# A change to a kernel

A Trainium2 kernel in raw Bass. Each change is traced through the code before it is run; then its result is given, and at the end why.

## The inputs

The reference program's inputs, by name, type and shape:

~~~text
x: float32 [3125, 64]
src: int32 [53125]
dst: int32 [53125]
edge_type_8: int32 [53125]
edge_weight: float32 [53125]
L0_gnn_weight_r: float32 [8, 64, 64]
L1_gnn_W_attn: float32 [64, 128]
L1_gnn_b_attn: float32 [64]
L1_gnn_w_out: float32 [64]
L2_gnn_Wxz: float32 [3, 64, 64]
L2_gnn_bxz: float32 [64]
L2_gnn_Whz: float32 [3, 64, 64]
L2_gnn_bhz: float32 [64]
L2_gnn_Wxr: float32 [3, 64, 64]
L2_gnn_bxr: float32 [64]
L2_gnn_Whr: float32 [3, 64, 64]
L2_gnn_bhr: float32 [64]
L2_gnn_Wxh: float32 [3, 64, 64]
L2_gnn_bxh: float32 [64]
L2_gnn_Whh: float32 [3, 64, 64]
L2_gnn_bhh: float32 [64]
L3_gnn_weight: float32 [64, 64]
L3_gnn_bias: float32 [64]
~~~

## The kernel

This version passes the check below. Parts that the changes do not touch are left out, as marked.

~~~python
from contextlib import ExitStack
import concourse.bass as bass
from concourse import mybir
from concourse.alu_op_type import AluOpType as ALU
F32, I32, BF16, I16 = mybir.dt.float32, mybir.dt.int32, mybir.dt.bfloat16, mybir.dt.int16
ACT = mybir.ActivationFunctionType
AX = mybir.AxisListType
PE_ENGINE = mybir.EngineType.PE
def gnn_kernel(nc, ins, out):
    P = 128
    N, D = ins["x"].shape
    E = ins["src"].shape[0]
    R = ins["L0_gnn_weight_r"].shape[0]
    NB = -(-N // P)
    NFULL = N // P
    NREST = N - NFULL * P
    T = -(-E // P)
    H = 8
    IT = T // (2 * H)
    assert IT * 2 * H == T and N < NB * P
    TC = -(-T // P)
    TL = T - (TC - 1) * P
# ... lines 23 to 31 stand in the diff
    CELLS = NODES * EXT
    DUMP = CELLS + (1 << 14)
    PAIRS = DUMP + T * P
    ZERO_STEPS = NB
    VB = N // P
# ... lines 37 to 42 left out
    MAIN = VB * P // BANK
# ... lines 44 to 46 left out
    GT = 4
    NG = -(-NB // GT)
# ... lines 49 to 57 left out
    with ctx:
        def sb(name, shape, dt=F32):
            return ctx.enter_context(nc.sbuf_tensor(name, shape, dt))
        def ps(name, shape, dt=F32):
            return ctx.enter_context(nc.psum_tensor(name, shape, dt))
        def sem(name):
            return ctx.enter_context(nc.semaphore(name))
        relation_rows = nc.dram_tensor("relation_rows", [NB * P, R * D], F32).ap()
        attention_rows = nc.dram_tensor("attention_rows", [NB * P, 2 * D], F32).ap()
# ... lines 67 to 70 left out
        def carve(mem, at, shape, dt=F32):
            n = 1
            for x in shape:
                n *= x
            words = n // 2 if dt in (BF16, I16) else n
            view = mem[:, at:at + words]
            view = view if dt == F32 else view.bitcast(dt)
# ... lines 78 to 84 stand in the diff
        tile_block, at = carve(big, at, [T])
        tile_ends, at = carve(big, at, [2, T])
        raw_dst, at = carve(big, at, [TC, P], I32)
        raw_src, at = carve(big, at, [TC, P], I32)
        raw_type, at = carve(big, at, [TC, P], I32)
        raw_weight, at = carve(big, at, [TC, P])
        src_hi_i, at = carve(big, at, [TC, P], I32)
        src_lo_i, at = carve(big, at, [TC, P], I32)
# ... lines 93 to 95 left out
        for _ in range(6):
# ... lines 97 to 99 left out
        local_bf, at = carve(big, at, [TC, P], BF16)
        idx_rel, at = carve(big, at, [T], I32)
        col_hi, at = carve(big, at, [T])
        col_lo, at = carve(big, at, [T])
        col_key, at = carve(big, at, [T])
        dump_at, at = carve(big, at, [T])
        dup_right, at = carve(big, at, [T, 7], BF16)
        degree_parts = dup_right[:, :, 0:3]
        w_rel, at = carve(big, at, [R, D])
        assert at <= T * D
        key_ring, eq = [], []
        at = 0
        for h in range(2):
            view, at = carve(big, at, [H * P])
            key_ring.append(view)
            view, at = carve(big, at, [H, P], BF16)
            eq.append(view)
        dup_seen, at = carve(big, at, [T + 2 * H, 4])
# ... lines 118 to 126 stand in the diff
        carried, at = carve(big, at, [EB - VB, NODES], BF16)
        Tx1, at = carve(big, at, [NB, D])
        assert at <= end
        support, at = carve(big, end, [EB, D])
        assert at <= T * D
        idx_src = sb("idx_src", [P, T], I32)
        col_local = sb("col_local", [P, T])
# ... lines 134 to 139 left out
        weight_e = score
# ... lines 141 to 160 left out
        dup_mask = sb("dup_mask", [P, 4])
# ... lines 162 to 165 left out
        ident = sb("ident", [P, P])
# ... lines 167 to 173 stand in the diff
        w_attn = sb("w_attn", [D, 2 * D])
        w_attn_t = sb("w_attn_t", [D, 2, D])
        b_attn = sb("b_attn", [P, D])
# ... lines 177 to 183 left out
        X = sb("X", [P, NB, D])
        Hn = sb("Hn", [P, NB, D])
        stat = [sb(f"stat{i}", [P, NB, 1]) for i in range(6)]
# ... lines 187 to 190 left out
        stage_mem = sb("stage_mem", [P, NB * 2 * D])
        stage = stage_mem[:, :].rearrange("p (b c) -> p b c", b=NB)
        xc, at = carve(stage_mem, 0, [NB, D])
        sq, _ = carve(stage_mem, at, [NB, D])
        shifted, at = carve(stage_mem, 0, [T])
        shift, at = carve(stage_mem, at, [T])
# ... lines 197 to 236 stand in the diff
        h_stack, at = carve(rings, at, [NODES])
        ext_t, _ = carve(rings, at, [BANK])
        ext_rest, at = carve(rings, at + BANK, [EB - VB, D])
# ... lines 240 to 254 stand in the diff
        raw_loaded = sem("raw_loaded")
# ... lines 256 to 274 left out
        mm_taken = [sem(f"mm_taken{k}") for k in range(4)]
        table_staged = sem("table_staged")
        passes = ["rel", "att"]
        table_stored = {k: sem(f"table_stored_{k}") for k in [*passes, "gcn"]}
        idx_copied = {k: sem(f"idx_copied_{k}") for k in passes}
        gathered = {k: [sem(f"gathered_{k}{h}") for h in range(2)] for k in passes}
        FREED = 2 * IT + 2
# ... lines 282 to 299 stand in the diff
        cells_turned = sem("cells_turned")
# ... lines 301 to 315 left out
        Tx1_ready = sem("Tx1_ready")
# ... lines 317 to 328 stand in the diff
        edge_vals_ready = sem("edge_vals_ready")
# ... lines 330 to 333 left out
        max_turned = sem("max_turned")
# ... lines 335 to 337 left out
        gates_done = sem("gates_done")
# ... lines 339 to 345 stand in the diff
        def nodes_of(i):
            if i == MAIN:
# ... lines 348 to 502 left out
        def _(pool):
# ... lines 504 to 516 left out
            pool.memset(zeros[:, :], 0.0).then_inc(consts_ready, 1)
            pool.iota(ext_col[:, :, 0], [[P, TC]], base=N - 1, channel_multiplier=1,
                      allow_small_or_imprecise_dtypes=True).then_inc(consts_ready, 1)
            pool.iota(lane_i[:, :], [[0, 4]], base=0, channel_multiplier=1).then_inc(consts_ready, 1)
            pool.iota(group_at[:, :], [[1, 4]], base=0, channel_multiplier=0).then_inc(consts_ready, 1)
            pool.iota(dump_at, [[P, T]], base=DUMP, channel_multiplier=1,
                      allow_small_or_imprecise_dtypes=True).then_inc(consts_ready, 1)
# ... lines 524 to 542 stand in the diff
                            ).then_inc(gathered[key][h], 16)
            def scatter(first, end):
                for t in range(first, end):
                    done = scattered[t // H % 2]
                    if t % H == 0 and t >= 2 * H:
                        pool.wait_ge(done, 16 * H * (t // (2 * H)))
# ... lines 549 to 561 stand in the diff
            pool.iota(node_at[:, VB * P:NODES], [[1, NODES - VB * P]], base=VB * P, channel_multiplier=0
                      ).then_inc(node_at_ready, 1)
            pool.wait_ge(table_stored["gcn"], 16)
# ... lines 565 to 569 left out
        def _(act):
            def std(k):
                act.wait_ge(var_ready, k + 1)
                act.activation(stat[3][:, :, :], stat[2][:, :, :], ACT.Sqrt).then_inc(std_ready, 1)
            def take_turned(s, to):
                for g in range(NG):
# ... lines 576 to 578 left out
                    act.activation(to[:, g * GT * P:g * GT * P + w], work[n % 2][0:D, 0:w], ACT.Copy
# ... lines 580 to 607 stand in the diff
                               banks[MAIN].rearrange("p (q b c) -> p q b c", q=QUADS, c=32), ACT.Copy).then_inc(ext_t_ready, 1)
            def take_extra(n, half):
                for g in range(NG):
                    w = min(GT, NB - g * GT) * P
                    act.wait_ge(extra_done, n + g + 1)
                    act.activation(h_stack[half * D:(half + 1) * D, g * GT * P:g * GT * P + w],
                                   work[3][half * D:(half + 1) * D, 0:w], ACT.Copy).then_inc(extra_taken, 1)
            def take_banks(k):
                for i in range(0, MAIN + 1, 2):
                    act.wait_ge(sums_done, k * (MAIN - 1) + (i + 1 if i < MAIN else 1))
                    act.activation(nodes_of(i), bank_cells(i), ACT.Copy).then_inc(bank_by_act, 1)
            std(0)
            for g in range(-(-PAIRED // GT)):
                w = min(GT, PAIRED - g * GT) * P
                act.wait_ge(pair_turned, g + 1)
                act.activation(hT_pair[:, g * GT * P:g * GT * P + w], work[g % 2][:, 0:w], ACT.Copy).then_inc(pair_taken, 1)
            for b in range(NB):
# ... lines 625 to 636 stand in the diff
            def attention_step(it, last):
                for h in range(2):
                    act.wait_ge(gathered["att"][h], (it + 1) * (16 * H))
                    if not last:
                        copy_indices(idx_src, it + 1, h, idx_copied["att"])
                    act.activation(edge_rows[:, bass.ds(it * (2 * H) + h * H, H), 0:D], rows2[h][:, :, D:2 * D],
                                   ACT.Copy).then_inc(rows_kept, 1)
                    act.wait_ge(bank_read, it * 2 + h + 3)
                    act.activation(msg[h][:, :, :], msg[h][:, :, :], ACT.Tanh).then_inc(tanh_ready, 1)
            with act.Fori(0, IT - 1) as it:
                attention_step(it, False)
# ... lines 648 to 654 stand in the diff
            take_banks(0)
# ... lines 656 to 668 left out
        def _(pe):
# ... lines 670 to 679 left out
            def clear(bank):
# ... lines 681 to 717 stand in the diff
                              ).then_inc(slot_free[key], 1)
                with pe.Fori(0, IT) as it:
                    for h in range(2):
                        _, at = nc.values_load_multi_w_load_instructions(
                            block_at[0:1, bass.ds(it * (2 * H) + h * H, H)], engines=[PE_ENGINE],
                            min_val=0, max_val=NB - 1,
                            skip_runtime_bounds_check_because="a node's block, below NB")
# ... lines 725 to 738 stand in the diff
                return pe.matmul(bank[half * D:(half + 1) * D, 0:w], rows_, cells, start=False, stop=False,
                                 skip_group_check=True)
# ... lines 741 to 846 left out
            for i in range(2):
                t = pe.transpose(work[3][0:D, i * D:(i + 1) * D], w_attn[:, i * D:(i + 1) * D], ident[0:D, 0:D])
# ... lines 849 to 859 stand in the diff
                    pe.wait_ge(mm_taken[1], g - 1)
                for b in range(g * GT, min((g + 1) * GT, NB)):
                    c = (b - g * GT) * P
# ... lines 863 to 869 stand in the diff
            for c in range(TC):
# ... lines 871 to 881 left out
            for i in range(2):
                for c in range(TC):
                    k = P if c < TC - 1 else TL
                    t = pe.matmul(work[1][0:k, i * TC + c:i * TC + c + 1], carries[0:1, i, c * P:c * P + k],
                                  ident[0:1, 0:1], start=True, stop=True)
            t.then_inc(carries_turned, 1)
            pe.wait_ge(max_ready, 1)
            for c in range(TC):
                k = P if c < TC - 1 else TL
# ... lines 891 to 899 stand in the diff
                turn_extra(6, Tx1, 1, 1 + NG + 1, b)
                g = b - 6 - NG
                if 0 <= g < NG:
                    pe.wait_ge(extra_taken, 1 + NG + 1 + NG + g)
                    for x in range(g * GT, min((g + 1) * GT, NB)):
                        c = (x - g * GT) * P
                        m = pe.matmul(work[3][:, c:c + 2 * D], h_stack[:, x * P:(x + 1) * P],
                                      w_stack[:, :, :].rearrange("d g f -> d (g f)"), start=True, stop=True,
                                      skip_group_check=True)
# ... lines 909 to 959 left out
        def _(dve):
            steps = [0]
            def then(ins):
                steps[0] += 1
                ins.then_inc(vec, 1)
                dve.wait_ge(vec, steps[0])
            def per_node(a):
                return a[:, :, :].to_broadcast([P, NB, D])
            def layernorm(k, sqrt_no):
# ... lines 969 to 973 left out
                dve.tensor_scalar(stat[2][:, :, :], stat[0][:, :, :], 1.0 / D, EPS, ALU.mult, ALU.add).then_inc(var_ready, 1)
                dve.wait_ge(std_ready, sqrt_no)
# ... lines 976 to 987 stand in the diff
                for w in range(2):
                    o = dve.tensor_scalar(onehot_t[h][:, w, :], local_ring[h][:, :], iota_part[:, w:w + 1], None,
# ... lines 990 to 1062 stand in the diff
                then(dve.tensor_tensor(rest, v, three[:, :, 0:1], ALU.subtract))
                then(dve.tensor_copy(three[:, :, 1:2], rest))
                then(dve.tensor_tensor(three[:, :, 2:3], rest, three[:, :, 1:2], ALU.subtract))
            def indices(key, out):
                then(dve.tensor_tensor(key_off, key, dump_at, ALU.subtract))
                then(dve.scalar_tensor_tensor(key_off, seen, 2.0, key_off, ALU.is_lt, ALU.mult))
                dve.tensor_tensor(out[:, :], key_off, dump_at, ALU.add).then_inc(idx_ready, 1)
# ... lines 1070 to 1152 left out
            dve.wait_ge(attn_w_turned, 1)
# ... lines 1154 to 1179 stand in the diff
            dve.tensor_tensor(stat[2][:, :, :], stat[0][:, :, :], stat[4][:, :, :], ALU.add).then_inc(var_ready, 1)
# ... lines 1181 to 1187 left out
            for g in range(NG):
                bs = slice(g * GT, min((g + 1) * GT, NB))
                n = bs.stop - bs.start
# ... lines 1191 to 1202 stand in the diff
            dve.sem_inc(rows_free["att"], 2)
            dve.sem_inc(bank_read, 2)
# ... lines 1205 to 1217 left out
                    dve.sem_inc(rows_free["att"], 1)
# ... lines 1219 to 1257 left out
                    then(dve.tensor_tensor(V[0:rows_, cs, e], V[0:rows_, cs, e], carry_cols[0:rows_, i, cs], ALU.max))
            then(scans())
            dve.tensor_tensor(flat(prefix), flat(prefix), flat(suffix), ALU.max).then_inc(max_ready, 1)
            dve.wait_ge(max_turned, 1)
# ... lines 1262 to 1276 stand in the diff
            dve.tensor_tensor(T_rows, Hn[:, :, :], per_node(dis), ALU.mult).then_inc(rows_scaled, 1)
            then(dve.tensor_tensor(bias_cheb[:, :, :], b_cheb[:, 0, :, :], b_cheb[:, 1, :, :], ALU.add))
# ... lines 1279 to 1286 left out
            for g in range(NG):
                bs = slice(g * GT, min((g + 1) * GT, NB))
# ... lines 1289 to 1349 left out
    shape = inputs["x"].shape
# ... lines 1351 to 1354 left out
~~~

## The check

Each version is built for the chip and then run in the instruction-level simulator with its race detector on. The run must end, and the outputs must be finite and agree with the reference within bounds. A version can fail by a data race, a semaphore race, a deadlock, NaN or inf, wrong values, a read of memory that it has not written, or a refusal by the build. The simulator fills memory that was never written with NaN and refuses most reads of bytes that still belong to an earlier tile.

## Change 1, to the kernel above

~~~diff
--- before.py
+++ after.py
@@ -23,9 +23,8 @@
     EFULL = E // P
     EREST = E - EFULL * P
     BANK = 512
-    ACC_BANKS = -(-(NB + 1) * D // BANK)
-    COUNTS = ACC_BANKS * BANK - 4 * (NB + 1)
-    assert COUNTS >= (NB + 1) * D
+    D1 = D + 1
+    PER_BANK = BANK // D1
     EB = -(-(N + T - 1) // P)
     EXT = EB * P
     NODES = NB * P
@@ -78,7 +77,7 @@
             if len(shape) == 2:
                 view = view.rearrange("p (a b) -> p a b", a=shape[0])
             return view, at + words
-        big = sb("big", [P, T * D])
+        big = sb("big", [P, T * D1])
         edge_rows = big[:, :].rearrange("p (t c) -> p t c", t=T)
         relation_stage, at = carve(big, 0, [NB, R * D])
         hT_pair, at = carve(big, at, [PAIRED * P])
@@ -118,9 +117,7 @@
         seen, at = carve(big, at, [T])
         key_off, at = carve(big, at, [T])
         assert at <= NB * R * D
-        pd, _ = carve(big, NB * R * D, [NB, D])
-        pd_rest, _ = carve(big, NB * R * D + NB * D, [NB, D])
-        hT_att, _ = carve(big, NB * R * D + 2 * NB * D, [NODES])
+        hT_att, _ = carve(big, NB * R * D, [NODES])
         hT_att = hT_att[0:D]
         slot_mem, at = carve(big, 0, [SLOTS, SLOT])
         turned_cells, end = carve(big, at, [TURNS, SLOT])
@@ -167,7 +164,6 @@
         iota_wide, _ = carve(big, 0, [2 * P])
         iota_row = sb("iota_row", [P, NB + 1])
         iota_bf = sb("iota_bf", [P, 2 * P], BF16)
-        ones_bf = sb("ones_bf", [P, 1], BF16)
         iota_part = sb("iota_part", [P, NB])
         zeros = sb("zeros", [P, BANK], BF16)
         fold_ident = sb("fold_ident", [P, D])
@@ -197,40 +193,39 @@
         expo, at = carve(stage_mem, at, [T])
         carry_f, at = carve(stage_mem, at, [2, T])
         carry_b, at = carve(stage_mem, at, [2, T])
-        count_parts, _ = carve(stage_mem, 3 * T, [T, 3], BF16)
-        weight_rest, _ = carve(stage_mem, 5 * T, [T, 1])
         degree_rest, _ = carve(stage_mem, 0, [T, 1])
         assert at <= NB * 2 * D
         carries = sb("carries", [1, 2, T])
         carry_cols = sb("carry_cols", [P, 2, TC])
         idx_ring = [sb(f"idx_ring{h}", [P, H], I32) for h in range(2)]
-        HOT, ROW, PART = H * (P + P // 2 + 2 * NB), H * 2 * D, H * 3 * D // 2
-        RINGS = 2 * (HOT + ROW + PART + 2 * H * D)
+        HOT, ROW = H * (2 * P + P // 2 + 2 * NB), H * 2 * D
+        RINGS = 2 * (HOT + ROW + 2 * H * D)
         rings = sb("rings", [P, RINGS])
         hot_ring = [rings[:, h * HOT:(h + 1) * HOT] for h in range(2)]
         row_ring = [rings[:, 2 * HOT + h * ROW:2 * HOT + (h + 1) * ROW] for h in range(2)]
-        part_ring = [rings[:, 2 * (HOT + ROW) + h * PART:2 * (HOT + ROW) + (h + 1) * PART] for h in range(2)]
         rows2 = [carve(row_ring[h], 0, [H, 2 * D])[0] for h in range(2)]
-        rows = [carve(row_ring[h], 0, [H, D])[0] for h in range(2)]
+        rows = [rows2[h][:, :, 0:D1] for h in range(2)]
         msg = [carve(rings, RINGS - (h + 1) * H * D, [H, D])[0] for h in range(2)]
         rest = [carve(rings, RINGS - (h + 3) * H * D, [H, D])[0] for h in range(2)]
-        parts = [carve(part_ring[h], 0, [H, 3 * D], BF16)[0] for h in range(2)]
         onehot, onehot_lo, onehot_hi, hi_parts = [], [], [], []
         onehot_t, local_ring = [], []
         for h in range(2):
             at = 0
-            for kept, shape in ((onehot, [H, 2 * P]), (onehot_lo, [H, P]), (onehot_hi, [H, NB]), (hi_parts, [H, 3 * NB])):
+            view, at = carve(hot_ring[h], at, [H, 2 * P])
+            onehot.append(view)
+            for kept, shape in ((onehot_lo, [H, P]), (onehot_hi, [H, NB]), (hi_parts, [H, 3 * NB])):
                 view, at = carve(hot_ring[h], at, shape, BF16)
                 kept.append(view)
             view, at = carve(hot_ring[h], 0, [H * P], BF16)
             local_ring.append(view)
-            view, at = carve(hot_ring[h], at, [2, H * P], BF16)
+            view, at = carve(hot_ring[h], at, [2, H * P])
             onehot_t.append(view)
+            assert at <= HOT
         V, at = carve(hot_ring[0], 0, [TC, P])
         prefix, at = carve(hot_ring[0], at, [TC, P])
         suffix, at = carve(hot_ring[1], 0, [TC, P])
-        attend_mem = sb("attend_mem", [P, (NB + 1) * 3 * D // 2])
-        attend_dst, _ = carve(attend_mem, 0, [NB + 1, 3 * D], BF16)
+        attend_mem = sb("attend_mem", [P, (NB + 1) * D])
+        attend_dst, _ = carve(attend_mem, 0, [NB + 1, D])
         T_rows, _ = carve(attend_mem, 0, [NB, D])
         sums_t, at = carve(rings, 0, [NODES])
         node_at, _ = carve(rings, 0, [NODES], I16)
@@ -240,15 +235,14 @@
         ext_parts, at = carve(rings, at, [EB - VB, 3 * D], BF16)
         assert at <= RINGS
         above = sb("above", [P, 1])
-        acc = ps("acc", [P, ACC_BANKS * BANK])
-        work = [ps(f"work{i}", [P, BANK]) for i in range(4)]
-        banks = [acc[:, i * BANK:(i + 1) * BANK] for i in range(ACC_BANKS)] + [w[:, :] for w in work]
-        assert ACC_BANKS == 4 and MAIN == 6
-        def rows_in(bank):
-            return bank[:, :].rearrange("p (t d) -> p t d", t=H)
-        msg_agg = [rows_in(work[h]) for h in range(2)]
-        rest_in = {"rel": [rows_in(work[1])] * 2, "agg": [rows_in(work[2 + h]) for h in range(2)]}
-        table_banks = [*banks[0:ACC_BANKS], *banks[ACC_BANKS + 2:]]
+        acc = ps("acc", [P, 8 * BANK])
+        banks = [acc[:, i * BANK:(i + 1) * BANK] for i in range(8)]
+        work = banks[4:8]
+        assert MAIN == 6 and (NB + 1) * P <= (MAIN + 1) * BANK and (NB + 1) % GT * P + 3 * NB <= BANK
+        node_sums = acc[0:D1]
+        degree_bank, dup_bank = work[2], work[3]
+        degree_at = (NB + 1) * P - MAIN * BANK
+        table_banks = [*banks[0:4], *banks[6:8]]
         raw_cleared = sem("raw_cleared")
         x_cleared = sem("x_cleared")
         consts_ready = sem("consts_ready")
@@ -282,18 +276,18 @@
         sum_passes = ["rel", "agg"]
         slot_free = {k: sem(f"slot_free_{k}") for k in [*sum_passes, "att"]}
         onehot_ready = {k: sem(f"onehot_ready_{k}") for k in [*sum_passes, "att"]}
-        msg_ready = {k: sem(f"msg_ready_{k}") for k in sum_passes}
-        part1_ready = {k: sem(f"part1_ready_{k}") for k in sum_passes}
-        rest_ready = {k: sem(f"rest_ready_{k}") for k in sum_passes}
-        part2_ready = {k: sem(f"part2_ready_{k}") for k in sum_passes}
         rows_free = {k: sem(f"rows_free_{k}") for k in passes}
         sums_taken = {k: sem(f"sums_taken_{k}") for k in sum_passes}
+        dups_read = sem("dups_read")
+        rows_copied = sem("rows_copied")
+        sums_by_act = sem("sums_by_act")
+        sums_by_dve = sem("sums_by_dve")
+        nodes_turned = sem("nodes_turned")
         keys_stored = sem("keys_stored")
         keys_here = [sem(f"keys_here{h}") for h in range(2)]
         keys_read = sem("keys_read")
         ext_loaded = sem("ext_loaded")
         ext_cleared = sem("ext_cleared")
-        dups_taken = sem("dups_taken")
         idx_ready = sem("idx_ready")
         zeroed = sem("zeroed")
         scattered = [sem(f"scattered{h}") for h in range(2)]
@@ -317,12 +311,12 @@
         last_done = sem("last_done")
         support_here = sem("support_here")
         local_here = [sem(f"local_here{h}") for h in range(2)]
-        pd_ready = sem("pd_ready")
         bank_read = sem("bank_read")
         tanh_ready = sem("tanh_ready")
         rows_kept = sem("rows_kept")
         prod_ready = sem("prod_ready")
         hi_ready = sem("hi_ready")
+        ones_ready = sem("ones_ready")
         scores_ready = sem("scores_ready")
         shifted_ready = sem("shifted_ready")
         scores_turned = sem("scores_turned")
@@ -339,7 +333,7 @@
         vec = sem("vec")
         out_stored = sem("out_stored")
         RAW_LOADS = 4 * 3 + 5
-        CONSTS = 14
+        CONSTS = 13
         PASS_SLOTS = VSLOTS + NB
         EXT_LOADS = EB - VB + 1
         block = ctx.enter_context(nc.Block())
@@ -524,19 +518,19 @@
             pool.wait_ge(consts_ready, 8)
             pool.affine_select(out=ident[:, :], in_=ident[:, :], compare_op=ALU.not_equal, fill=1.0,
                                base=0, pattern=[[-1, P]], channel_multiplier=1).then_inc(consts_ready, 1)
-            pool.memset(ones_bf[:, :], 1.0).then_inc(consts_ready, 1)
             pool.tensor_copy(iota_row[:, :], iota_wide[:, 0:NB + 1]).then_inc(consts_ready, 1)
             pool.tensor_copy(iota_bf[:, :], iota_wide).then_inc(consts_ready, 1)
             pool.memset(attend_dst[:, NB, :], 0.0).then_inc(consts_ready, 1)
             pool.memset(same_flags[:, TC * P:TC * P + 1], 0.0).then_inc(consts_ready, 1)
-            def gather(key, table, ring, width, stores):
+            def gather(key, table, ring, width, stores, shares):
                 pool.wait_ge(table_stored[key], 16 * stores)
                 with pool.Fori(0, IT) as it:
                     for h in range(2):
-                        pool.wait_ge(rows_free[key], it * 2 + h + 1)
                         pool.wait_ge(idx_copied[key], it * 2 + h + 1)
-                        pool.nop(nofuse=True)
                         for u in range(H):
+                            if u % (H // shares) == 0:
+                                pool.wait_ge(rows_free[key], it * (2 * shares) + (h * shares + u * shares // H + 1))
+                                pool.nop(nofuse=True)
                             pool.indirect_dma_start(
                                 ring[h][:, u, 0:width], None, table,
                                 bass.IndirectOffsetOnAxis(ap=idx_ring[h][:, u:u + 1], axis=0),
@@ -549,13 +543,14 @@
                     pool.indirect_dma_start(pairs_by_src, bass.IndirectOffsetOnAxis(ap=idx_by_src[:, t:t + 1], axis=0),
                                             pair_val[:, t:t + 1], None).then_inc(done, 16)
             pair_val = dup_val[:, 2 * H:]
-            gather("rel", relation_rows.rearrange("n (r f) -> (n r) f", r=R), rows, D, 5)
+            pool.wait_ge(ones_ready, 2)
+            gather("rel", relation_rows.rearrange("n (r f) -> (n r) f", r=R), rows, D, 5, 2)
             pool.wait_ge(zeroed, 16 * ZERO_STEPS)
             pool.wait_ge(idx_ready, 1)
             scatter(0, EARLY)
-            gather("att", attention_rows, rows2, 2 * D, 1)
+            gather("att", attention_rows, rows2, 2 * D, 1, 1)
             scatter(EARLY, T)
-            pool.wait_ge(slot_free["agg"], FREED)
+            pool.wait_ge(nodes_turned, 2)
             for k in range(SPANS - 1):
                 pool.iota(node_at[:, k * SPAN_CELLS:(k + 1) * SPAN_CELLS], [[32, QUADS], [P, SPAN], [1, 32]],
                           base=k * SPAN_CELLS, channel_multiplier=0).then_inc(node_at_ready, 1)
@@ -580,28 +575,24 @@
                                    ).then_inc(turn_taken, 1)
             def copy_indices(index, it, h, sem):
                 act.activation(idx_ring[h][:, :], index[:, bass.ds(it * (2 * H) + h * H, H)], ACT.Copy).then_inc(sem, 1)
-            def split_messages(key, index=None):
-                if index is not None:
+            def feed_relations():
+                for h in range(2):
+                    copy_indices(idx_rel, 0, h, idx_copied["rel"])
+                with act.Fori(0, IT - 1) as it:
                     for h in range(2):
-                        copy_indices(index, 0, h, idx_copied[key])
-                def step(it, last):
+                        act.wait_ge(gathered["rel"][h], (it + 1) * (16 * H))
+                        copy_indices(idx_rel, it + 1, h, idx_copied["rel"])
+            def copy_rows():
+                with act.Fori(0, IT) as it:
                     for h in range(2):
-                        if key == "rel":
-                            act.wait_ge(slot_free[key], it * 2 + h + 1)
-                            source = rows[h]
-                        else:
-                            act.wait_ge(msg_ready[key], it * 2 + h + 1)
-                            source = msg_agg[h]
-                        if index is not None:
-                            act.wait_ge(gathered[key][h], (it + 1) * (16 * H))
-                            if not last:
-                                copy_indices(index, it + 1, h, idx_copied[key])
-                        act.activation(parts[h][:, :, 0:D], source[:, :, :], ACT.Copy).then_inc(part1_ready[key], 1)
-                        act.wait_ge(rest_ready[key], it * 2 + h + 1)
-                        act.activation(parts[h][:, :, D:2 * D], rest_in[key][h], ACT.Copy).then_inc(part2_ready[key], 1)
-                with act.Fori(0, IT - 1) as it:
-                    step(it, False)
-                step(IT - 1, True)
+                        act.wait_ge(slot_free["agg"], it * 2 + h + 1)
+                        act.activation(rows[h][:, :, :], edge_rows[:, bass.ds(it * (2 * H) + h * H, H), :], ACT.Copy
+                                       ).then_inc(rows_copied, 1)
+            def take_sums(key):
+                act.wait_ge(slot_free[key], FREED)
+                for i in range(0, MAIN + 1, 2):
+                    w = min(BANK, NODES - i * BANK)
+                    act.activation(sums_t[0:D1, i * BANK:i * BANK + w], banks[i][0:D1, 0:w], ACT.Copy).then_inc(sums_by_act, 1)
             def take_ext(k):
                 act.wait_ge(slot_done, k * PASS_SLOTS + VSLOTS)
                 act.activation(ext_t.rearrange("p (b q c) -> p q b c", q=QUADS, c=32),
@@ -625,12 +616,13 @@
                 act.wait_ge(mm_done[0], b + 1)
                 act.activation(relation_stage[:, b, :], table_banks[b % len(table_banks)], ACT.Copy).then_inc(mm_taken[0], 1)
             act.wait_ge(prep_taken, 1)
-            split_messages("rel", idx_rel)
+            feed_relations()
+            take_sums("rel")
             act.wait_ge(var_ready, 2)
             act.activation(stat[3][:, :, :], stat[2][:, :, :], ACT.Sqrt).then_inc(std_ready, 1)
             std(2)
             take_turned(0, hT_att)
-            act.wait_ge(pd_ready, 1)
+            act.wait_ge(mm_taken[1], NG)
             for h in range(2):
                 copy_indices(idx_src, 0, h, idx_copied["att"])
             act.wait_ge(idx_ready, 1)
@@ -648,7 +640,9 @@
             attention_step(IT - 1, True)
             act.wait_ge(expo_ready, 1)
             act.activation(weight_e[:, :], expo[:, :], ACT.Exp).then_inc(weight_ready, 1)
-            split_messages("agg")
+            act.wait_ge(ones_ready, 3)
+            copy_rows()
+            take_sums("agg")
             std(3)
             take_ext(0)
             take_extra(1, 0)
@@ -681,37 +675,47 @@
                 return pe.matmul(bank, zeros[:, 0:P], zeros[:, :], start=True, stop=False, skip_group_check=True)
             def clear_sums(key, wait=None):
                 if wait is not None:
-                    pe.wait_ge(wait, 1)
-                for i in range(ACC_BANKS):
+                    pe.wait_ge(wait, 2)
+                for i in range(MAIN + 1):
                     m = clear(banks[i])
-                    if i >= ACC_BANKS - 2:
+                    if i >= MAIN - 1:
                         m.then_inc(slot_free[key], 1)
-            def add_up(key, counted):
+            def add_up(key):
                 with pe.Fori(0, IT) as it:
                     for h in range(2):
                         _, at = nc.values_load_multi_w_load_instructions(
                             block_at[0:1, bass.ds(it * (2 * H) + h * H, H)], engines=[PE_ENGINE], min_val=0, max_val=NB - 1,
                             skip_runtime_bounds_check_because="a node's block, below NB")
-                        pe.wait_ge(onehot_ready[key], it * 2 + h + (2 if key == "rel" else 1))
+                        pe.wait_ge(onehot_ready[key], it * 2 + h + 1)
+                        if key == "rel":
+                            pe.wait_ge(gathered[key][h], (it + 1) * (16 * H))
+                        else:
+                            pe.wait_ge(rows_copied, it * 2 + h + 1)
                         for u in range(H):
-                            there = acc[:, bass.ds(at[u] * D, 2 * D)]
-                            n, what = counted(it, h * H + u)
-                            counts_there = acc[:, bass.ds(at[u] * 3 + COUNTS, 6)]
                             for w in range(2):
-                                hot = onehot[h][:, u, w * P:(w + 1) * P]
-                                for k in range(3):
-                                    m = pe.matmul(there[:, w * D:(w + 1) * D], hot,
-                                                  parts[h][:, u, k * D:(k + 1) * D],
-                                                  start=False, stop=False, skip_group_check=True)
-                                m = pe.matmul(counts_there[:, 3 * w:3 * w + n], hot, what,
+                                m = pe.matmul(node_sums[:, bass.ds(at[u] * P + w * P, P)], rows[h][:, u, :],
+                                              onehot[h][:, u, w * P:(w + 1) * P],
                                               start=False, stop=False, skip_group_check=True)
                             if key == "rel":
-                                m = pe.matmul(work[0][:, 0:3 * NB], onehot_lo[h][:, u, :], hi_parts[h][:, u, :],
-                                              start=False, stop=False, skip_group_check=True)
-                                m = pe.matmul(work[2 + h][:, u * 7:(u + 1) * 7], eq[h][:, u, :],
+                                if u % (H // 2) == H // 2 - 1:
+                                    m.then_inc(rows_free[key], 1)
+                                m = pe.matmul(degree_bank[:, degree_at:degree_at + 3 * NB], onehot_lo[h][:, u, :],
+                                              hi_parts[h][:, u, :], start=False, stop=False, skip_group_check=True)
+                        if key == "rel":
+                            pe.wait_ge(dups_read, it * 2 + h + 2)
+                            for u in range(H):
+                                m = pe.matmul(dup_bank[:, u * 7:(u + 1) * 7], eq[h][:, u, :],
                                               dup_right[:, bass.ds(it * (2 * H) + (h * H + u), 1), :]
                                               .rearrange("p a c -> p (a c)"), start=True, stop=True, skip_group_check=True)
                         m.then_inc(slot_free[key], 1)
+            def turn_nodes(k):
+                pe.wait_ge(sums_by_act, (k + 1) * (MAIN // 2 + 1))
+                pe.wait_ge(sums_by_dve, (k + 1) * (MAIN // 2))
+                for b in range(NB):
+                    c = b // PER_BANK * BANK + b % PER_BANK * D1
+                    t = pe.matmul(acc[:, c:c + D1], sums_t[0:D1, b * P:(b + 1) * P], ident[0:D1, 0:D1],
+                                  start=True, stop=True, skip_group_check=True)
+                t.then_inc(nodes_turned, 1)
             def look_up(key):
                 for h in range(2):
                     pe.matmul(work[2 + h][:, :], zeros[:, 0:P], zeros[:, :], start=True, stop=True
@@ -725,14 +729,10 @@
                         pe.wait_ge(onehot_ready[key], it * 2 + h + 1)
                         pe.wait_ge(bank_read, it * 2 + h + 1)
                         for u in range(H):
-                            there = (attend_dst[:, :, :].rearrange("p b c -> p (b c)")
-                                     [:, bass.ds(at[u] * (3 * D), 6 * D)])
+                            there = (attend_dst[:, :, :].rearrange("p b c -> p (b c)")[:, bass.ds(at[u] * D, 2 * D)])
                             for w in range(2):
-                                for part in range(3):
-                                    m = pe.matmul(work[2 + h][:, u * D:(u + 1) * D],
-                                                  onehot_t[h][:, w, u * P:(u + 1) * P],
-                                                  there[:, (3 * w + part) * D:(3 * w + part + 1) * D],
-                                                  start=(w == 0 and part == 0), stop=False, skip_group_check=True)
+                                m = pe.matmul(work[2 + h][:, u * D:(u + 1) * D], onehot_t[h][:, w, u * P:(u + 1) * P],
+                                              there[:, w * D:(w + 1) * D], start=(w == 0), stop=False, skip_group_check=True)
                         m.then_inc(slot_free[key], 1)
             def rows_times(bank, half, rows_, cells):
                 w = cells.shape[-1]
@@ -849,11 +849,11 @@
             t.then_inc(attn_w_turned, 1)
             pe.wait_ge(tile_info_ready, 1)
             pe.wait_ge(attn_w_taken, 1)
-            pe.matmul(work[0][:, 0:3 * NB], zeros[:, 0:P], zeros[:, 0:3 * NB], start=True, stop=False, skip_group_check=True)
             clear_sums("rel")
-            add_up("rel", counted=lambda it, u: (1, ones_bf[:, :]))
+            add_up("rel")
+            turn_nodes(0)
             turn(0, Hn, 2)
-            pe.wait_ge(dups_taken, 2)
+            pe.wait_ge(dups_read, 2 * IT + 2)
             for g in range(NG):
                 pe.wait_ge(turn_taken, g + 1)
                 if g >= 2:
@@ -863,7 +863,6 @@
                     m = pe.matmul(work[2 + g % 2][:, c:c + 2 * D], hT_att[:, b * P:(b + 1) * P],
                                   w_attn_t[:, :, :].rearrange("d a j -> d (a j)"), start=True, stop=True)
                 m.then_inc(mm_done[1], 1)
-            pe.wait_ge(pd_ready, 1)
             pe.wait_ge(mm_taken[1], NG)
             look_up("att")
             pe.wait_ge(shifted_ready, 1)
@@ -891,9 +890,9 @@
                 t = pe.transpose(work[2][:, c * P:c * P + k], prefix[0:k, c, :], ident[0:k, 0:k])
             t.then_inc(max_turned, 1)
             clear_sums("agg", sums_taken["rel"])
-            add_up("agg", counted=lambda it, u: (3, count_parts[:, bass.ds(it * (2 * H) + u, 1), :]
-                                                 .rearrange("p a c -> p (a c)")))
-            pe.wait_ge(sums_taken["agg"], 1)
+            add_up("agg")
+            turn_nodes(1)
+            pe.wait_ge(sums_taken["agg"], 2)
             propagate(0, lambda b: turn_extra(6, Hn, 0, 1, b))
             turn_sums(0)
             def second_extra(b):
@@ -976,12 +975,6 @@
                 then(dve.reciprocal(stat[4][:, :, :], stat[3][:, :, :]))
                 then(dve.tensor_tensor(sq[:, :, :], xc[:, :, :], per_node(stat[4]), ALU.mult))
                 dve.tensor_single_scalar(Hn[:, :, :], sq[:, :, :], 0.0, ALU.max).then_inc(h_ready, 1)
-            def split():
-                part = [attend_dst[:, 0:NB, k * D:(k + 1) * D] for k in range(3)]
-                then(dve.tensor_copy(part[0], pd))
-                then(dve.tensor_tensor(pd_rest, pd, part[0], ALU.subtract))
-                then(dve.tensor_copy(part[1], pd_rest))
-                dve.tensor_tensor(part[2], pd_rest, part[1], ALU.subtract).then_inc(pd_ready, 1)
             def onehot_rows(key, here, it, h):
                 dve.wait_ge(here[h], (it + 1) * 16)
                 dve.wait_ge(slot_free[key], it * 2 + h + 1)
@@ -990,73 +983,74 @@
                                           ALU.is_equal)
                 o.then_inc(onehot_ready[key], 1)
             def take_dups(it, h):
-                got = work[2 + h][:, 0:7 * H].rearrange("p (u k) -> p u k", k=7)
+                got = dup_bank[:, 0:7 * H].rearrange("p (u k) -> p u k", k=7)
                 cols = bass.ds(it * (2 * H) + h * H, H)
                 dve.tensor_reduce(dup_val[:, cols], got[:, :, 0:3], AX.X, ALU.add)
                 return dve.tensor_tensor(dup_seen[:, cols, :], got[:, :, 3:7],
-                                         dup_mask[:, :].unsqueeze(1).to_broadcast([P, H, 4]), ALU.mult)
-            def split_rest(key, it, h, source):
-                dve.wait_ge(part1_ready[key], it * 2 + h + 1)
-                if key == "rel":
-                    dve.wait_ge(onehot_ready[key], it * 2 + h + 1)
-                return dve.tensor_tensor(rest_in[key][h], source[:, :, :], parts[h][:, :, 0:D], ALU.subtract
-                                         ).then_inc(rest_ready[key], 1)
-            def split_last(key, it, h):
-                dve.wait_ge(part2_ready[key], it * 2 + h + 1)
-                return dve.tensor_tensor(parts[h][:, :, 2 * D:3 * D], rest_in[key][h], parts[h][:, :, D:2 * D],
-                                         ALU.subtract)
-            def make_messages(key, weight):
-                if key == "rel":
-                    dve.sem_inc(rows_free[key], 2)
-                    dve.sem_inc(keys_read, 2)
-                    dve.sem_inc(onehot_ready[key], 1)
+                                         dup_mask[:, :].unsqueeze(1).to_broadcast([P, H, 4]), ALU.mult
+                                         ).then_inc(dups_read, 1)
+            def relation_hots():
+                dve.sem_inc(rows_free["rel"], 4)
+                dve.sem_inc(keys_read, 2)
+                dve.wait_ge(table_stored["rel"], 16 * 5)
                 with dve.Fori(0, IT) as it:
                     for h in range(2):
                         cols = bass.ds(it * (2 * H) + h * H, H)
-                        dve.wait_ge(slot_free[key], it * 2 + h + 1)
-                        if key == "rel":
-                            dve.wait_ge(gathered[key][h], (it + 1) * (16 * H))
-                            take_dups(it, h)
-                            source = rows[h]
-                        else:
-                            source = msg_agg[h]
-                            dve.tensor_tensor(msg_agg[h], edge_rows[:, cols, :],
-                                              weight[:, cols].unsqueeze(2).to_broadcast([P, H, D]), ALU.mult
-                                              ).then_inc(msg_ready[key], 1)
-                        if key == "rel":
-                            dve.tensor_tensor(onehot_hi[h][:, :, :],
-                                              iota_row[:, 0:NB].unsqueeze(1).to_broadcast([P, H, NB]),
-                                              col_hi[:, cols].unsqueeze(2).to_broadcast([P, H, NB]),
-                                              ALU.is_equal).then_inc(hi_ready, 1)
+                        dve.wait_ge(slot_free["rel"], it * 2 + h + 1)
+                        take_dups(it, h)
+                        dve.tensor_tensor(onehot_hi[h][:, :, :],
+                                          iota_row[:, 0:NB].unsqueeze(1).to_broadcast([P, H, NB]),
+                                          col_hi[:, cols].unsqueeze(2).to_broadcast([P, H, NB]),
+                                          ALU.is_equal).then_inc(hi_ready, 1)
+                        dve.wait_ge(keys_here[h], (it + 1) * 16)
+                        for u in range(H):
+                            col = bass.ds(it * (2 * H) + (h * H + u), 1)
+                            o = dve.tensor_scalar(eq[h][:, u, :], key_ring[h][:, u * P:(u + 1) * P], col_key[:, col], None,
+                                                  ALU.is_equal)
+                        o.then_inc(keys_read, 1)
                         for u in range(H):
                             col = bass.ds(it * (2 * H) + (h * H + u), 1)
                             dve.tensor_scalar(onehot[h][:, u, :], iota_bf[:, :], col_local[:, col], None, ALU.is_equal)
-                            if key == "rel":
-                                dve.tensor_scalar(onehot_lo[h][:, u, :], iota_bf[:, 0:P], col_lo[:, col], None, ALU.is_equal)
-                            if key == "rel" and u == 1:
-                                dve.wait_ge(hi_ready, it * 2 + h + 1)
-                                dve.tensor_tensor(hi_parts[h].rearrange("p t (k b) -> p t k b", k=3),
-                                                  onehot_hi[h].unsqueeze(2).to_broadcast([P, H, 3, NB]),
-                                                  degree_parts[:, cols, :].unsqueeze(3).to_broadcast([P, H, 3, NB]),
-                                                  ALU.mult)
-                            if u == H // 2 - 1:
-                                split_rest(key, it, h, source)
-                                if key == "rel":
-                                    dve.wait_ge(rest_ready[key], it * 2 + h + 1)
-                                    dve.sem_inc(rows_free[key], 1)
-                        if key == "rel":
-                            dve.wait_ge(keys_here[h], (it + 1) * 16)
-                            for u in range(H):
-                                col = bass.ds(it * (2 * H) + (h * H + u), 1)
-                                o = dve.tensor_scalar(eq[h][:, u, :], key_ring[h][:, u * P:(u + 1) * P], col_key[:, col], None,
-                                                      ALU.is_equal)
-                            o.then_inc(keys_read, 1)
-                        split_last(key, it, h).then_inc(onehot_ready[key], 1)
+                            dve.tensor_scalar(onehot_lo[h][:, u, :], iota_bf[:, 0:P], col_lo[:, col], None, ALU.is_equal)
+                        dve.wait_ge(hi_ready, it * 2 + h + 1)
+                        dve.tensor_tensor(hi_parts[h].rearrange("p t (k b) -> p t k b", k=3),
+                                          onehot_hi[h].unsqueeze(2).to_broadcast([P, H, 3, NB]),
+                                          degree_parts[:, cols, :].unsqueeze(3).to_broadcast([P, H, 3, NB]), ALU.mult
+                                          ).then_inc(onehot_ready["rel"], 1)
+            def weighted_hots():
+                with dve.Fori(0, IT) as it:
+                    for h in range(2):
+                        dve.wait_ge(slot_free["agg"], it * 2 + h + 1)
+                        for u in range(H):
+                            col = bass.ds(it * (2 * H) + (h * H + u), 1)
+                            o = dve.tensor_scalar(onehot[h][:, u, :], iota_bf[:, :], col_local[:, col], weight_e[:, col],
+                                                  ALU.is_equal, ALU.mult)
+                        o.then_inc(onehot_ready["agg"], 1)
             S = acc[:, 0:NB * D].rearrange("p (b d) -> p b d", b=NB)
             count = stat[5]
-            def take_counts():
-                then(dve.tensor_reduce(count[:, :, :], acc[:, COUNTS:COUNTS + 3 * NB].rearrange("p (b k) -> p b k", k=3),
-                                       AX.X, ALU.add))
+            whole_banks = NB // PER_BANK * PER_BANK
+            def node_parts(to):
+                n = whole_banks // PER_BANK
+                got = acc[:, 0:n * BANK].rearrange("p (a x) -> p a x", a=n)[:, :, 0:PER_BANK * D1]
+                left = acc[:, n * BANK:n * BANK + (NB - whole_banks) * D1]
+                return ((to[:, 0:whole_banks, :].rearrange("p (a j) c -> p a j c", a=n),
+                         got.rearrange("p a (j c) -> p a j c", c=D1)),
+                        (to[:, whole_banks:NB, :], left.rearrange("p (j c) -> p j c", c=D1)))
+            def take_sums(key):
+                dve.wait_ge(slot_free[key], FREED)
+                for i in range(1, MAIN + 1, 2):
+                    dve.tensor_copy(sums_t[0:D1, i * BANK:(i + 1) * BANK], banks[i][0:D1, :]).then_inc(sums_by_dve, 1)
+            def take_counts(k):
+                dve.wait_ge(nodes_turned, k + 1)
+                for to, got in node_parts(count):
+                    o = dve.tensor_copy(to, got[..., D:D1])
+                then(o)
+            def divided_sums(key):
+                then(dve.reciprocal(stat[4][:, :, :], stat[0 if key == "rel" else 1][:, :, :]))
+                for (to, got), (by, _) in zip(node_parts(xc), node_parts(stat[4])):
+                    dve.tensor_tensor(to, got[..., 0:D], by.to_broadcast([*to.shape]), ALU.mult
+                                      ).then_inc(sums_taken[key], 1)
+                dve.wait_ge(sums_taken[key], 2)
             def split_columns(values, three, rest):
                 v = values[:, :].unsqueeze(2)
                 then(dve.tensor_copy(three[:, :, 0:1], v))
@@ -1154,26 +1148,28 @@
             dve.tensor_copy(w_attn_t[:, :, :].rearrange("d a j -> d (a j)"), work[3][0:D, 0:2 * D]).then_inc(attn_w_taken, 1)
             dve.wait_ge(ext_loaded, 16 * EXT_LOADS)
             dve.tensor_copy(ext_node_f[:, :], ext_node[:, :])
-            make_messages("rel", None)
+            for h in range(2):
+                dve.memset(rows[h][:, :, D:D1], 1.0).then_inc(ones_ready, 1)
+            relation_hots()
+            dve.wait_ge(slot_free["rel"], FREED - 1)
+            take_dups(IT, 0)
             dve.wait_ge(slot_free["rel"], FREED)
-            for h in range(2):
-                take_dups(IT, h).then_inc(dups_taken, 1)
-            dve.wait_ge(dups_taken, 2)
+            take_dups(IT, 1)
+            take_sums("rel")
+            dve.wait_ge(dups_read, 2 * IT + 2)
             then(dve.tensor_reduce(seen, dup_seen[:, 2 * H:, :], AX.X, ALU.add))
             indices(col_key, idx_by_src)
-            take_counts()
+            take_counts(0)
             then(dve.tensor_single_scalar(stat[0][:, :, :], count[:, :, :], 1.0, ALU.max))
             then(dve.tensor_single_scalar(stat[1][:, :, :], count[:, :, :], 1.0, ALU.min))
-            then(dve.reciprocal(stat[4][:, :, :], stat[0][:, :, :]))
-            dve.tensor_tensor(xc[:, :, :], S, per_node(stat[4]), ALU.mult).then_inc(sums_taken["rel"], 1)
-            dve.wait_ge(sums_taken["rel"], 1)
+            divided_sums("rel")
             then(dve.tensor_single_scalar(sq[:, :, :], xc[:, :, :], 1.0 - KEEP, ALU.mult))
             then(dve.scalar_tensor_tensor(xc[:, :, :], Hn[:, :, :], KEEP, sq[:, :, :], ALU.mult, ALU.add))
             then(dve.scalar_tensor_tensor(sq[:, :, :], xc[:, :, :], 0.0, Hn[:, :, :], ALU.max, ALU.subtract))
             then(dve.tensor_tensor(xc[:, :, :], sq[:, :, :], per_node(stat[1]), ALU.mult))
             then(dve.tensor_tensor(sq[:, :, :], xc[:, :, :], Hn[:, :, :], ALU.add))
             then(dve.tensor_tensor(X[:, :, :], X[:, :, :], sq[:, :, :], ALU.add))
-            then(dve.tensor_reduce(stat[5][:, :, :], work[0][:, 0:3 * NB].rearrange("p (k b) -> p b k", k=3), AX.X, ALU.add))
+            then(dve.tensor_reduce(stat[5][:, :, :], degree_bank[:, degree_at:degree_at + 3 * NB].rearrange("p (k b) -> p b k", k=3), AX.X, ALU.add))
             then(dve.tensor_single_scalar(stat[1][:, :, :], stat[5][:, :, :], 0.0, ALU.is_gt))
             then(dve.tensor_tensor(stat[0][:, :, :], stat[5][:, :, :], stat[1][:, :, :], ALU.mult))
             then(dve.tensor_scalar(stat[4][:, :, :], stat[1][:, :, :], -1.0, 1.0, ALU.mult, ALU.add))
@@ -1191,12 +1187,12 @@
                 dve.wait_ge(mm_done[1], g + 1)
                 got = work[2 + g % 2][:, 0:n * 2 * D].rearrange("p (b a j) -> p b a j", b=n, a=2)
                 dve.tensor_copy(stage[:, bs, 0:D], got[:, :, 0, :])
-                dve.tensor_tensor(pd[:, bs, :], got[:, :, 1, :], b_attn[:, :].unsqueeze(1).to_broadcast([P, n, D]),
+                dve.tensor_tensor(attend_dst[:, bs, :], got[:, :, 1, :], b_attn[:, :].unsqueeze(1).to_broadcast([P, n, D]),
                                   ALU.add).then_inc(mm_taken[1], 1)
             dve.wait_ge(h_ready, 2)
             dve.tensor_copy(stage[:, :, D:2 * D], Hn[:, :, :]).then_inc(table_staged, 1)
             dve.wait_ge(mm_taken[1], NG)
-            split()
+            dve.memset(edge_rows[:, :, D:D1], 1.0).then_inc(ones_ready, 1)
             then(dve.scalar_tensor_tensor(rest[0][:, 0, :], w_out[:, :], -1.0, w_out[:, :], ALU.mult, ALU.max))
             then(dve.tensor_reduce(above[:, :], rest[0][:, 0, :], AX.X, ALU.add))
             then(dve.tensor_scalar(above[:, :], above[:, :], 1.0 + 2.0 ** -10, 1.0, ALU.mult, ALU.add))
@@ -1262,15 +1258,12 @@
             then(dve.tensor_scalar(shift, work[2][:, 0:T], above[:, 0:1], None, ALU.subtract))
             dve.tensor_tensor(expo, score[:, :], shift, ALU.subtract).then_inc(expo_ready, 1)
             dve.wait_ge(weight_ready, 1)
-            split_columns(weight_e, count_parts, weight_rest)
-            make_messages("agg", weight_e)
-            dve.wait_ge(slot_free["agg"], FREED)
-            take_counts()
+            weighted_hots()
+            take_sums("agg")
+            take_counts(1)
             then(dve.tensor_single_scalar(stat[0][:, :, :], count[:, :, :], 0.0, ALU.is_equal))
             then(dve.tensor_tensor(stat[1][:, :, :], stat[0][:, :, :], count[:, :, :], ALU.add))
-            then(dve.reciprocal(stat[4][:, :, :], stat[1][:, :, :]))
-            dve.tensor_tensor(xc, S, per_node(stat[4]), ALU.mult).then_inc(sums_taken["agg"], 1)
-            dve.wait_ge(sums_taken["agg"], 1)
+            divided_sums("agg")
             then(dve.tensor_tensor(X[:, :, :], X[:, :, :], xc, ALU.add))
             layernorm(2, 4)
             dve.wait_ge(h_ready, 3)
~~~

### Trace

1. The diff, hunk by hunk.
 - Constants: `ACC_BANKS`/`COUNTS` go; `D1 = D + 1` and `PER_BANK = BANK // D1` come in.
 - `big` becomes `T * D1` wide, so `edge_rows` has a stride of `D1`; `pd`, `pd_rest` and `ones_bf` go; `hT_att` moves to `NB * R * D`.
 - Rings: `onehot` and `onehot_t` become fp32, `HOT` grows, `part_ring` goes, `rows` becomes `rows2[h][:, :, 0:D1]`, `attend_dst` becomes fp32.
 - PSUM: one `acc` of 8 banks, `work = banks[4:8]`, `degree_bank = work[2]`, `dup_bank = work[3]`.
 - Semaphores: `msg_ready`, `part*`, `rest_ready`, `dups_taken` and `pd_ready` go; `dups_read`, `rows_copied`, `sums_by_act`, `sums_by_dve`, `nodes_turned` and `ones_ready` come in; `CONSTS` is 13.
 - Pool: `gather` gets `shares`, waits on `ones_ready`, and waits on `nodes_turned` before `node_at`.
 - ACT: `feed_relations`, `copy_rows`, `take_sums`.
 - PE: `clear_sums` over `MAIN + 1` banks, a transposed `add_up`, `turn_nodes`, a single-part `look_up`.
 - DVE: `relation_hots`, `weighted_hots`, `node_parts`, `take_sums`, `divided_sums`, two sets of ones columns.

2. Shapes. `H * D` fills one bank in `look_up`, so D = 64, D1 = 65 and PER_BANK = 7. `MAIN == 6` with `(NB + 1) * P <= 3584` puts NB at 25 to 27. With NB = 25, `degree_at` = 26*128 - 3072 = 256, and the degrees take columns 256 to 330 of bank 6. Node sums reach at most column 26*128 = 3328, which is bank 6 column 255. The two are disjoint. NB = 25 is used below.

3. Ring sizes. `onehot` takes 2048 words, `onehot_lo` 512, `onehot_hi` 100 and `hi_parts` 300: 2960, equal to `HOT` = 8*(256+64+50). `onehot_t` ends at 512+2048 = 2560. `RINGS` goes from 9504 to 10016 words (2 KiB more), `big` grows by 4*T bytes, and `attend_mem` loses about 3.3 KiB. Growth is small.

4. Relation pass, duplicates: can one `dup_bank` serve both halves? `clear_sums` gives `slot_free` two increments (i = 5, 6). At slot 0 DVE waits for 1 and reads bank 7, whose old table results land in the unused first 2H columns; slot 1 does the same, making `dups_read` 2. PE at slot 0 waits `it * 2 + h + 2` = 2, then writes. At slot s PE waits s+2, which is DVE's read in slot s+1, of the result of s-1; that read needs `slot_free` >= s+2, which PE reached by finishing s-1. At the last slot PE needs 2*IT+1; DVE supplies it after `wait_ge(slot_free["rel"], FREED - 1)`. No cycle, and no overwrite before the read.

5. Relation rows. DVE adds 4 to `rows_free`. Slot s, share q waits 2s+q+1, so slots 0 and 1 start at once. Slot 2, share 0 needs 5, which PE adds at u = 3 of slot 0, after its two node matmuls for u = 3. PE has waited on `gathered` for that slot, and ACT recopies indices only after the same count. PE's increments follow DVE's through `onehot_ready`. The ones columns precede the gathers through `wait_ge(ones_ready, 2)`, and each gather writes only columns 0:64. That closes.

6. Accumulation. Every `clear` matmul has `start=True` over 128 columns and a whole bank, so the written bits are set everywhere, and the later `start=False` matmuls into 65 partitions add. The Trainium skill's PSUM page says bits are kept per quadrant and column; the degree columns in bank 6 were cleared by the same matmul. `dup_bank` is another bank, so its `start=True` does no harm.

7. Collecting sums. ACT copies banks 0, 2, 4, 6 (four increments) and DVE 1, 3, 5 (three). `turn_nodes(k)` waits 4(k+1) and 3(k+1). Block 24 goes to bank 3, column 3*65. `node_parts` covers 21 blocks and then 4, so `sums_taken` rises by 2, matching both `wait_ge(wait, 2)` and `wait_ge(sums_taken["agg"], 2)`.
 `sums_t` overlies `hot_ring[0]` and part of `hot_ring[1]`, and the loads of `local_ring` use those bytes. The line that issues them is left out, so that ordering stays undecided.

8. Ones in `edge_rows`. DVE's memset of column 64 follows `mm_taken[1]` = NG, so PE has finished `hT_att`. ACT writes columns 0:64 at stride 65, which are other bytes. `copy_rows` waits `ones_ready` 3 and then `slot_free["agg"]` >= s+1, so slot s-2 has been read. This part holds.

9. Attention lookup. `attend_dst` is written by DVE with the increments of `mm_taken[1]`, and both PE and ACT wait for NG. Block NB is zeroed by Pool among the constants. fp32 is paired with fp32 in each of these matmuls. Closed by `pe.wait_ge(mm_taken[1], NG)`.

10. The enlarged clear before the aggregate pass: does anything else still live in the added banks? The loop is now `for i in range(MAIN + 1)`, so banks 4, 5 and 6 (`work[0]`, `work[1]`, `work[2]`) are overwritten too; before, only the four `acc` banks were. PE's order there is contiguous in the printed lines:
 `t = pe.transpose(work[2][:, c * P:c * P + k], prefix[0:k, c, :], ident[0:k, 0:k])`, then `t.then_inc(max_turned, 1)`, then `clear_sums("agg", sums_taken["rel"])`.
 The maxima are therefore in bank 6 when the clear is issued.

11. Who reads them? DVE runs `dve.wait_ge(max_turned, 1)` and then `tensor_scalar(shift, work[2][:, 0:T], above[:, 0:1], None, ALU.subtract)`. That is bank 6, columns 0 to T-1, on all partitions.

12. Does PE wait for that read? Its only wait in `clear_sums` is `pe.wait_ge(sums_taken["rel"], 2)`. Those two increments come from `divided_sums("rel")`, far earlier on DVE, before layernorm and the attention pass; PE has since passed waits such as `max_ready`. The wait is met at once. PE then writes banks 0 to 5 and clears bank 6, with no semaphore incremented after the `shift` read in between. The first such wait is `onehot_ready["agg"]` in `add_up`, after the clear.

13. Could PE's clears of banks 0 to 5 provide the order by delay? They are six matmuls, and time is not an order. The Trainium skill's PSUM page says TensorE writing and VectorE reading one bank and quadrant together is a collision, to be guarded by semaphore per bank. Even without an overlap in time, the zeroing write and the read of the same bytes are unordered. In the earlier text `clear_sums` touched only `banks[0:4]`, and the aggregate pass reached `work[2]` only through DVE's own `msg_agg`, so this conflict is new.

14. The other added banks: bank 4 held `scores_turned` columns and bank 5 `carries_turned` columns, which DVE consumes before `max_ready`, and PE waits for that before the clear. In the relation pass `work[3]` is not cleared, and `attn_w_taken` precedes the clear of the rest. Only bank 6 is exposed.

15. Weighing. Slot counts, ones columns, and the two-share gather hold on the printed lines, and the `local_ring` load is undecided. The zeroing of bank 6 against the read of `work[2][:, 0:T]` is unordered on every schedule, so the race detector should report it before values are compared. If the clear won in time, `shift` would also lose its maxima, but the race comes first. Forecast: a data race in PSUM between PE's `clear(banks[6])` and DVE's `shift`.

Verdict before the run: it fails with a data race (chance of passing: 5 in 100).

### Result

The version failed with a data race.

~~~text
PsumBankConflict: PSUM bank conflict (core 0): DVE READ(acc) and the earlier PE WRITE(acc) both use PSUM bank 6, partitions 0-31, and nothing orders them: the earlier instruction is PE instruction #2691 and engine DVE is only synchronized with PE instructions through #2684.
Prior Instruction I-3321 :  PE Matmult out=[dt.float32@acc_set+3072:[[4096, 128], [1, 512]]] in=[dt.bfloat16@zeros_set:[[512, 128], [1, 512]], dt.bfloat16@zeros_set:[[512, 128], [1, 128]]] start_tensor_calc=True stop_tensor_calc=False tile_size=(128, 128) tile_position=(0, 0)  update:S[slot_free_agg]++1
Current Instruction I-5533 : DVE TensorScalarPtr wait:S[max_turned]>=1 out=[dt.float32@stage_mem_set+416:[[3200, 128], [1, 416]]] in=[dt.float32@acc_set+3072:[[4096, 128], [1, 416]], dt.float32@above_set:[[1, 128], [1, 1]]] op0=AluOpType.subtract reverse0=False op1=AluOpType.bypass reverse1=False apply_transpose=False is_tensor_scalar_addr=False is_scalar_tensor_tensor=False is_tensor_tensor_scan=False negate_second_output=False  update:S[vec]++1
~~~

## Trying a fix

Steps 10 to 13 found this fault. PE #2691, I-3321, is the clear of bank 6 at `acc_set+3072`; DVE I-5533 is the `shift` read of 416 columns there, ordered only through #2684. PE must wait for that read: `expo_ready` follows its completion on `vec`.

~~~diff
--- before.py
+++ after.py
@@ -890,4 +890,5 @@
                 t = pe.transpose(work[2][:, c * P:c * P + k], prefix[0:k, c, :], ident[0:k, 0:k])
             t.then_inc(max_turned, 1)
+            pe.wait_ge(expo_ready, 1)
             clear_sums("agg", sums_taken["rel"])
             add_up("agg")
~~~

DVE waits on `vec` after the `shift` read and only then issues the `expo` instruction that raises `expo_ready`, so the clear follows the read. DVE needs only `max_turned` from PE there, which comes earlier, so no cycle forms. The count is 1, as in ACT's wait. The aggregate pass mirrors the relation pass, but the left-out slot loads into `big` may miss ACT's new reads of `edge_rows`; that is the main remaining risk. Chance of passing: 82 in 100.

The patched version passed the check.

The passing run confirms that PE's wait on `expo_ready` cures the reported fault; the patched version was not run on a chip. The wait also holds the clears of banks 0 to 5, and all of them until `expo` is done, so their overlap with `shift` and `expo` is given up; no other line of the change is. The forecast's worry about loads into `big` rested on left-out lines; the check reported nothing there.

## Why change 1 failed

The rule that decides the case is on the Trainium skill's PSUM page: two engines on one bank and quadrant need a semaphore between them. A signal that the maxima were produced does not say that they have been read.

In the kernel before the change `clear_sums` stayed in banks 0 to 3. `work[2]` was next written as `rest_in["agg"]` by DVE, after its own read.

A chip is exposed too (not run): the page gives `PSUM_COLLISION` with wrong reads if they overlap, and an earlier clear zeroes the maxima.

The trace in hindsight. The trace's forecast was right; steps 10 to 13 decided it.

Step 13 is false in "reached `work[2]` only through DVE's own `msg_agg`": `msg_agg` was `work[0]` and `work[1]`; `work[2]` was `rest_in["agg"]`. The order on DVE still held, by its wait on `vec` after the `shift` read. Step 2 is false in "column 26*128 = 3328, which is bank 6 column 255": 3328 - 3072 = 256, and the last sum column is 3327. Step 4's "old table results" is incomplete: on partitions 0 to 63 the `w_attn` transposes came later.

The message confirms NB = 25 (3200 = 25 * 128) and T = 416. Step 7's `local_ring` doubt rested on left-out lines; the patched version, with the same code there, drew no report.

To carry over. When a PSUM clear loop is extended to more banks, list for each added bank the last reads and writes by other engines and check that semaphores order the clear after all of them, not merely after the result was produced.
